# A change to a kernel

A Trainium2 kernel in raw Bass. Each change is traced through the code before it is run; then its result is given, and at the end why.

## The inputs

From the reference program:

~~~python
kernel_name = 'mk_conv_attn_hybrid_d2_conv_nchw256_r2_8558f2'
~~~

The reference program's inputs, by name, type and shape:

~~~text
x: float32 [8, 128, 32, 32]
L0_conv_dw_w: float32 [128, 1, 3, 3]
L0_conv_dw_b: float32 [128]
L0_conv_om_w: float32 [216, 128]
L0_conv_om_b: float32 [216]
L0_conv_vp_w: float32 [128, 128]
L0_conv_vp_b: float32 [128]
L0_conv_op_w: float32 [128, 128]
L1_attn_Wq: float32 [128, 256]
L1_attn_bq: float32 [256]
L1_attn_Wk: float32 [128, 256]
L1_attn_bk: float32 [256]
L1_attn_Wv: float32 [128, 128]
L1_attn_bv: float32 [128]
L1_attn_Wo: float32 [128, 128]
L1_attn_bo: float32 [128]
L1_attn_rel_bias: float32 [8, 65]
L1_attn_ln1_g: float32 [128]
L1_attn_ln1_b: float32 [128]
L1_attn_W_lin: float32 [128, 128]
L1_attn_b_lin: float32 [128]
L1_attn_ln2_g: float32 [128]
L1_attn_ln2_b: float32 [128]
L1_ffn_Wr: float32 [128, 8]
L1_ffn_br: float32 [8]
L1_ffn_ln_g: float32 [8, 128]
L1_ffn_ln_b: float32 [8, 128]
L1_ffn_W1: float32 [8, 128, 512]
L1_ffn_b1: float32 [8, 512]
L1_ffn_W2: float32 [8, 512, 128]
L1_ffn_b2: float32 [8, 128]
~~~

## The kernel

This version passes the check below. Parts that the changes do not touch are left out, as marked.

~~~python
from contextlib import ExitStack
import concourse.bass as bass
from concourse import mybir
ALU = mybir.AluOpType
ACT = mybir.ActivationFunctionType
AX = mybir.AxisListType
F32 = mybir.dt.float32
I32 = mybir.dt.int32
BF16 = mybir.dt.bfloat16
U32 = mybir.dt.uint32
P = 128
IMAGES, SIDE = 8, 32
PIX = SIDE * SIDE
TOK = IMAGES * PIX
CH = 512
HALF = SIDE // 2
NCH = TOK // CH
TPC = CH // P
GROUPS, CG, K = 8, 16, 9
GK = GROUPS * K
WIN5 = 25
PAD3, PAD5 = SIDE + 2, SIDE + 4
HEADS, DK, DV = 8, 32, 16
REACH = 32
QB = 32
QW = QB + 2 * REACH
UB = 4
EXPERTS, HID = 8, 512
HC = HID // P
NEG = -1e9
REGION = TOK + P
BLOCKS = 2 * TOK // P + EXPERTS
# ... lines 33 to 36 left out
NBX = 8
EPS = 1e-5
def sb(nc, st, name, shape, dt=F32):
    return st.enter_context(nc.sbuf_tensor(name, shape, dt))
def ps(nc, st, name, shape=(P, CH), dt=F32):
    return st.enter_context(nc.psum_tensor(name, list(shape), dt))
def sem(nc, st, name):
    return st.enter_context(nc.semaphore(name))
def front(nc, d, X, VP, OM, flag):
    with ExitStack() as st:
# ... lines 47 to 63 left out
        ahead = sb(nc, st, "f_ahead", [P, 1])
# ... lines 65 to 72 left out
        p_dw = [ps(nc, st, f"f_pdw{h}") for h in range(2)]
        p_stat = p_dw[0]
        p_val = [ps(nc, st, f"f_pval{h}") for h in range(2)]
        p_om = [ps(nc, st, f"f_pom{h}") for h in range(4)]
# ... lines 77 to 99 left out
        with nc.Block() as block:
# ... lines 101 to 115 left out
            def _(act):
                act.wait_ge(cleared, 4)
                act.activation(ahead[:], eps[:], ACT.Sqrt)
# ... lines 119 to 122 left out
                def image(n, j):
# ... lines 124 to 130 left out
                    for h in range(2):
                        act.wait_ge(val_done, n * 2 + h + 1)
                        act.activation(
                            VP[:, bass.ds(n, 1), 2 + h * HALF:2 + (h + 1) * HALF, 2:2 + SIDE]
                            .rearrange("p o a b -> p (o a) b"),
                            p_val[h][:].rearrange("p (a b) -> p a b", a=HALF),
# ... lines 137 to 139 left out
            def _(dve):
# ... lines 141 to 144 left out
                for n in range(IMAGES):
                    dve.wait_ge(x_in[n // 2], 32)
                    for h in range(2):
                        last = dve.bn_stats(stats[:, n, h, :], X[:, n * PIX + h * CH:n * PIX + (h + 1) * CH])
                    last.then_inc(folded, 1)
                for n in range(IMAGES):
                    dve.wait_ge(folded, n + 1)
                    last = dve.bn_aggr(mv[:, n, :], stats[:, n, :, :])
                last.then_inc(stat, 1)
# ... lines 154 to 167 left out
                def taps(n, j):
# ... lines 169 to 171 left out
                    for k in range(PT, K):
                        for h in range(2):
                            out = omin[j][:, h * CH:(h + 1) * CH].rearrange("p (a b) -> p a b", a=HALF)
                            src = xnp[j][:, k // 3 + h * HALF:k // 3 + (h + 1) * HALF, k % 3:k % 3 + SIDE]
                            if k == PT:
                                dve.wait_ge(dw_done, n * 2 + h + 1)
                                before = p_dw[h][:].rearrange("p (a b) -> p a b", a=HALF)
# ... lines 179 to 207 left out
            def _(pe):
# ... lines 209 to 217 left out
                def offsets(n, j):
                    if not isinstance(n, int) or n:
                        pe.wait_ge(om_out, n * 4)
                    for q in range(4):
                        pe.wait_ge(tap_done, n * TD + (TD - 1 + q // 2))
                        for t in range(2):
                            last = pe.matmul(p_om[q][:, t * 3 * GK:(t + 1) * 3 * GK],
                                             omin[j][:, (2 * q + t) * P:(2 * q + t + 1) * P], omT[:],
                                             start=True, stop=True)
                        last.then_inc(om_done, 1)
                def image(n, j):
                    pe.wait_ge(normed, n + 1)
                    if not isinstance(n, int) or n:
                        pe.wait_ge(val_out, n * 2)
                    for h in range(2):
                        pe.matmul(p_val[h][:], vpT[:],
                                  xnp[j][:, 1 + h * HALF:1 + (h + 1) * HALF, 1:1 + SIDE],
                                  start=True, stop=True).then_inc(val_done, 1)
                    for h in range(2):
                        if not isinstance(n, int) or n:
                            pe.wait_ge(tap_done, n * TD - TD + h + 1)
                        for k in range(PT):
                            last = pe.matmul(p_dw[h][:], diag[k][:],
                                             xnp[j][:, k // 3 + h * HALF:k // 3 + (h + 1) * HALF,
                                                    k % 3:k % 3 + SIDE],
                                             start=(k == 0), stop=(k == PT - 1))
                        last.then_inc(dw_done, 1)
                    if not isinstance(n, int) or n:
                        offsets(n - 1, 1 - j)
                images(pe, image)
                offsets(IMAGES - 1, 1)
                pe.wait_ge(stat, 6)
                pe.transpose(p_stat[0:1, 0:P], fone[:], ident[:]).then_inc(avg, 1)
def sample_fast(nc, d, X, VP, OM):
    ROWS = 3 * GROUPS * 5
    pool_taps = (1, 5, 8, 12, 15, 19, 22)
    dve_taps = [t for t in range(WIN5) if t not in pool_taps]
    TAPS = dict(a=dve_taps[1::2], b=dve_taps[0::2], c=pool_taps)
    kind = {t: k for k in TAPS for t in TAPS[k]}
    NA, NBT, NC = (len(TAPS[k]) for k in "abc")
    ND = NA + NBT
    LAGS = dict(a=4, c=7)
    CLOSE, TAKE = 11, 14
    ROUNDS = (8, 12, 16)
    with ExitStack() as st:
        ident = sb(nc, st, "s_ident", [P, P], BF16)
        sel = sb(nc, st, "s_sel", [ROWS, 5, P], BF16)
        opT = sb(nc, st, "s_opT", [P, P])
        zero = sb(nc, st, "s_zero", [P, 1])
        MY = sb(nc, st, "s_MY", [P, 3, TPC, GK])
        PR = sb(nc, st, "s_PR", [P, 3, 3, TPC, GK])
        fac = sb(nc, st, "s_fac", [P, 2, 3, TPC, GK])
        rest = sb(nc, st, "s_rest", [P, TPC, 5, GROUPS * 5])
        parts = sb(nc, st, "s_parts", [P, TPC, 5, 3, GROUPS * 5], BF16)
        AT = [sb(nc, st, f"s_AT{j}", [ROWS, 5, CH], BF16) for j in range(2)]
        prod_a = [sb(nc, st, f"s_pa{i}", [P, CH]) for i in range(3)]
        prod_b = [sb(nc, st, f"s_pb{i}", [P, CH]) for i in range(3)]
# ... lines 275 to 286 stand in the diff
        cleared = sem(nc, st, "s_cleared")
        step = sem(nc, st, "s_step")
        sized = sem(nc, st, "s_sized")
        coef = sem(nc, st, "s_coef")
        high = sem(nc, st, "s_high")
        left = sem(nc, st, "s_left")
        mid = sem(nc, st, "s_mid")
        low = sem(nc, st, "s_low")
        turned = sem(nc, st, "s_turned")
        stored = sem(nc, st, "s_stored")
        bc = sem(nc, st, "s_bc")
        mul = sem(nc, st, "s_mul")
        widened = sem(nc, st, "s_widened")
        mul_c = sem(nc, st, "s_mul_c")
        summed = sem(nc, st, "s_summed")
        sum_a = sem(nc, st, "s_sum_a")
        sum_c = sem(nc, st, "s_sum_c")
        outp = sem(nc, st, "s_outp")
        resid = sem(nc, st, "s_resid")
        STEPS = 2
        def known(c):
            return isinstance(c, int)
        def chunks(eng, chunk):
            chunk(0, 0, 0)
            chunk(1, 1, 0)
            with eng.Fori(1, IMAGES - 1) as n:
                chunk(n * 2, 0, n)
                chunk(n * 2 + 1, 1, n)
            chunk(NCH - 2, 0, IMAGES - 1)
            chunk(NCH - 1, 1, IMAGES - 1)
        def window(n, h, t):
            y, x = t // 5, t % 5
            return VP[:, bass.ds(n, 1), h * HALF + y:h * HALF + y + HALF, x:x + SIDE] \
                .rearrange("p o a b -> p (o a) b")
        with nc.Block() as block:
            @block.sync
            def _(sp):
                sp.dma_start(prod_a[0][:, 0:P], d["c_ident"]).then_inc(w_in, 16)
                sp.dma_start(opT[:], d["op_wT"]).then_inc(w_in, 16)
                sp.dma_start(PR[0:ROWS].rearrange("p a b t k -> p (a b t k)")[:, 0:5 * P],
                             d["c_select"].rearrange("r b c -> r (b c)")).then_inc(w_in, 16)
            @block.gpsimd
            def _(pool):
                nc.gpsimd.memset(zero[:], 0.0).then_inc(zeroed, 1)
                def chunk(c, j, n):
                    for t in range(WIN5):
                        if kind[t] == "b" and t != TAPS["b"][0]:
                            b = TAPS["b"].index(t)
                            pool.wait_ge(mul, c * ND + dve_taps.index(t) + 1)
                            if b == 1:
                                if not known(c) or c >= 2:
# ... lines 338 to 344 left out
                        if kind[t] == "c":
                            i = TAPS["c"].index(t)
                            k = (j * NC + i) % 2
                            pool.wait_ge(widened, c * NC + i + 1)
                            if not known(c) or c * NC + i >= 2:
                                pool.wait_ge(sum_c, c * NC + i - 1)
                            nc.gpsimd.tensor_tensor(
                                prod_c[k][:].rearrange("p (a b) -> p a b", a=HALF),
                                wide[k][:].rearrange("p (a b) -> p a b", a=HALF),
                                window(n, j, t), ALU.mult).then_inc(mul_c, 1)
                chunks(pool, chunk)
            @block.scalar
            def _(act):
                act.wait_ge(w_in, 48)
                act.wait_ge(zeroed, 1)
                act.activation(ident[:], prod_a[0][:, 0:P], ACT.Copy)\
                   .then_inc(cast, 1)
                act.activation(sel[:].rearrange("p b c -> p (b c)"),
                               PR[0:ROWS].rearrange("p a b t k -> p (a b t k)")[:, 0:5 * P], ACT.Copy)\
                   .then_inc(cast, 1)
                def factors(c):
                    off = OM[:, bass.ds(c * TPC, TPC), 0:2 * GK].rearrange("p t (a k) -> p a t k", a=2)
                    if not known(c) or c:
                        act.wait_ge(step, c * STEPS)
                    act.activation(fac[:, :, 1], off, ACT.Abs).then_inc(sized, 1)
                    act.activation(fac[:, :, 0], off, ACT.Relu, scale=-1.0)
                    act.activation(fac[:, :, 2], off, ACT.Relu)
                    act.wait_ge(sized, c * 2 + 1)
                    act.activation(fac[:, :, 1], fac[:, :, 1], ACT.Copy, scale=-1.0, bias=1.0).then_inc(sized, 1)
                def take_high(c):
                    act.wait_ge(coef, c * 9 + 9)
                    if not known(c) or c:
                        act.wait_ge(turned, c * 3)
                    for t in range(TPC):
                        act.activation(parts[:, t, :, 0].rearrange("p q (g b) -> p q g b", b=5),
                                       A[:, t].rearrange("p g (q b) -> p q g b", b=5),
                                       ACT.Copy).then_inc(high, 1)
                def clear():
                    act.activation(p_A[:, 0:TPC * GROUPS * WIN5],
                                   zero[:].to_broadcast([P, TPC * GROUPS * WIN5]), ACT.Copy)\
                       .then_inc(cleared, 1)
                def take_mid(c):
                    act.wait_ge(left, c * TPC + TPC)
                    act.activation(parts[:, :, :, 1], rest[:], ACT.Copy).then_inc(mid, 1)
                    clear()
                def store_rows(c, j, r):
                    if r == 0 and (not known(c) or c >= 2):
# ... lines 392 to 398 stand in the diff
                        if ahead and t == 0:
                            take_high(c + 1)
                        if t == 2 and (not known(c) or c + 2 < NCH):
                            factors(c + 2)
                        if ahead and t == 5:
                            take_mid(c + 1)
                        if ahead and t in (13, 16, 20):
                            store_rows(c + 1, 1 - j, (13, 16, 20).index(t))
                        if kind[t] == "c":
                            i = TAPS["c"].index(t)
# ... lines 409 to 415 stand in the diff
                clear()
                take_high(0)
                take_mid(0)
                for r in range(3):
                    store_rows(0, 0, r)
                chunks(act, chunk)
            @block.vector
            def _(dve):
                WEIGHT_STEPS = 13
                def weights(c, k):
                    m = OM[:, bass.ds(c * TPC, TPC), 2 * GK:3 * GK]
                    b = c * STEPS
                    if k == 0:
                        dve.wait_ge(sized, c * 2 + 2)
                        dve.tensor_tensor(MY[:], fac[:, 0],
                                          m.rearrange("p (o t) k -> p o t k", o=1).to_broadcast([P, 3, TPC, GK]),
                                          ALU.mult).then_inc(step, 1)
                    elif k < 4:
                        if k == 1:
                            dve.wait_ge(step, b + 1)
                        q = k - 1
                        ins = dve.tensor_tensor(
                            PR[:, q].rearrange("p r t k -> p r (t k)"), MY[:].rearrange("p r t k -> p r (t k)"),
                            fac[:, 1, q].rearrange("p (o t) k -> p o (t k)", o=1).to_broadcast([P, 3, TPC * GK]),
                            ALU.mult)
                        if q == 2:
                            ins.then_inc(step, 1)
                    else:
                        i = k - 4
                        q, r = i // 3, i % 3
                        v = A.rearrange("p t g (a b) -> p (t g) a b", a=5)[:, :, r:r + 3, q:q + 3]
                        w = PR[:, q, r].rearrange("p t (g a b) -> p (t g) a b", a=3, b=3)
                        if i:
                            dve.wait_ge(coef, c * 9 + i)
                        else:
                            dve.wait_ge(step, b + 2)
                            dve.wait_ge(cleared, c + 1)
                        dve.tensor_tensor(v, v, w, ALU.add).then_inc(coef, 1)
                def split_rest(c):
                    dve.wait_ge(high, c * TPC + TPC)
                    for t in range(TPC):
                        dve.tensor_tensor(rest[:, t].rearrange("p q (g b) -> p q g b", b=5),
                                          A[:, t].rearrange("p g (q b) -> p q g b", b=5),
                                          parts[:, t, :, 0].rearrange("p q (g b) -> p q g b", b=5),
                                          ALU.subtract).then_inc(left, 1)
                def split_low(c):
                    dve.wait_ge(mid, c + 1)
                    dve.tensor_tensor(parts[:, :, :, 2], rest[:], parts[:, :, :, 1], ALU.subtract)\
                       .then_inc(low, 1)
                def multiply(c, n, h, t):
                    dve.wait_ge(bc, c * WIN5 + t + 1)
                    if kind[t] == "a":
                        a = TAPS["a"].index(t)
                        out = prod_a[a % 3]
                        if not known(c) or c * NA + a >= 3:
                            dve.wait_ge(sum_a, c * NA + a - 2)
                    else:
                        b = TAPS["b"].index(t)
                        out = prod_b[b % 3]
                        if b >= 3:
                            dve.wait_ge(summed, c * (NBT - 1) + max(b - 3, 1))
# ... lines 477 to 483 stand in the diff
                    cols = X[:, bass.ds(c * CH, CH)]
                    dve.tensor_tensor(cols, cols, p_out[j][:], ALU.add).then_inc(resid, 1)
                def chunk(c, j, n):
                    for t in range(WIN5):
                        if kind[t] != "c":
                            multiply(c, n, j, t)
                        if not known(c) or c + 1 < NCH:
                            if t == 1:
                                split_rest(c + 1)
                            if t == 5:
                                split_low(c + 1)
                        if (not known(c) or c + 2 < NCH) and 5 <= t < 5 + WEIGHT_STEPS:
                            weights(c + 2, t - 5)
                        if t == TAKE and (not known(c) or c):
                            residual(c - 1, 1 - j)
                dve.wait_ge(cast, 2)
                for k in range(WEIGHT_STEPS):
                    weights(0, k)
                split_rest(0)
                split_low(0)
                for k in range(WEIGHT_STEPS):
                    weights(1, k)
                chunks(dve, chunk)
                residual(NCH - 1, 1)
# ... lines 508 to 534 stand in the diff
                        a = TAPS["a"].index(t)
                        pe.wait_ge(mul, c * ND + dve_taps.index(t) + 1)
                        if a == 0 and (not known(c) or c >= 2):
                            pe.wait_ge(resid, c - 1)
                        pe.matmul(p_out[j][:], opT[:], prod_a[a % 3][:], start=(a == 0), stop=False)\
                          .then_inc(sum_a, 1)
                    else:
                        i = TAPS["c"].index(t)
                        pe.wait_ge(mul_c, c * NC + i + 1)
                        pe.matmul(p_out[j][:], opT[:], prod_c[(j * NC + i) % 2][:], start=False, stop=False)\
                          .then_inc(sum_c, 1)
                def close(c, j):
                    pe.wait_ge(summed, c * (NBT - 1) + (NBT - 1))
                    pe.matmul(p_out[j][:], opT[:], acc[j][:], start=False, stop=True).then_inc(outp, 1)
                def sums_due(c, j, t):
                    for k in "ac":
                        b = t - LAGS[k]
                        if b < 0 and kind[b + WIN5] == k and (not known(c) or c):
                            sum_up(c - 1, 1 - j, b + WIN5)
                        if 0 <= b < WIN5 and kind[b] == k:
                            sum_up(c, j, b)
                def chunk(c, j, n):
                    for t in range(WIN5):
                        spread(c, j, t)
                        sums_due(c, j, t)
                        if t in ROUNDS and (not known(c) or c + 1 < NCH):
                            turn(c + 1, ROUNDS.index(t))
                        if t == CLOSE and (not known(c) or c):
                            close(c - 1, 1 - j)
                for r in range(3):
                    turn(0, r)
                chunks(pe, chunk)
                for t in range(max(LAGS.values())):
                    for k in "ac":
                        b = t + WIN5 - LAGS[k]
                        if b < WIN5 and kind[b] == k:
                            sum_up(NCH - 1, 1, b)
                close(NCH - 1, 1)
def sample_general(nc, d, X, VP, OM, flag):
    TPI = PIX // P
    with ExitStack() as st:
# ... lines 576 to 584 left out
        AGT = sb(nc, st, "g_AGT", [P, TPI, P])
# ... lines 586 to 589 left out
        p_tr = [ps(nc, st, f"g_ptr{i}") for i in range(2)]
        p_s = ps(nc, st, "g_ps", (P, P))
        p_st = ps(nc, st, "g_pst", (P, P))
        p_o = ps(nc, st, "g_po", (P, P))
# ... lines 594 to 610 left out
        with nc.Block() as block:
# ... lines 612 to 675 left out
            def _(act):
                far = act.value_load(flag[0:1, 0:1])
                with act.If(far > 0):
                    with act.Fori(0, IMAGES) as n:
                        for h in range(2):
                            act.wait_ge(vturn, n + 1)
                            act.activation(VT[:, h * 4:h * 4 + 4].rearrange("p m c -> p (m c)"), p_tr[h][:],
                                           ACT.Copy).then_inc(vout, 1)
                        with act.Fori(0, TPI) as t:
# ... lines 685 to 691 left out
                            with act.Fori(0, GROUPS) as g:
                                cg = c * GROUPS + g
                                act.wait_ge(applied, cg)
                                for h in range(2):
                                    act.wait_ge(turned, cg * 2 + h + 1)
                                    act.activation(AGT[:, h * 4:h * 4 + 4].rearrange("p m c -> p (m c)"),
                                                   p_tr[h][:], ACT.Copy).then_inc(moved, 1)
                act.nop()
            @block.tensor
            def _(pe):
                far = pe.value_load(flag[0:1, 0:1])
                with pe.If(far > 0):
                    pe.wait_ge(w_in, 16 * (IMAGES + 5))
                    with pe.Fori(0, IMAGES) as n:
                        pe.wait_ge(image, n + 1)
                        pe.wait_ge(moved, n * (TPI * (2 + 2 * GROUPS)))
                        for m in range(TPI):
                            last = pe.transpose(p_tr[m // 4][:, (m % 4) * P:(m % 4 + 1) * P],
                                                VC[:, m * P:(m + 1) * P], ident[:])
                        last.then_inc(vturn, 1)
                        with pe.Fori(0, TPI) as t:
                            c = n * TPI + t
                            with pe.Fori(0, GROUPS) as g:
# ... lines 715 to 718 left out
                                for m in range(TPI):
                                    last = pe.transpose(p_tr[m // 4][:, (m % 4) * P:(m % 4 + 1) * P],
                                                        AG[:, m * P:(m + 1) * P], ident[:])
                                    if m % 4 == 3:
                                        last.then_inc(turned, 1)
                                pe.wait_ge(moved, c * (2 + 2 * GROUPS) + 2 + 2 * g + 2)
                                for m in range(TPI):
                                    last = pe.matmul(p_s[:, bass.ds(g * CG, CG)], AGT[:, m, :],
                                                     VT[:, m, bass.ds(g * CG, CG)],
                                                     start=(m == 0), stop=(m == TPI - 1))
                                last.then_inc(applied, 1)
# ... lines 730 to 743 left out
def within(c):
    return not isinstance(c, int) or 0 <= c < NCH
# ... lines 746 to 753 left out
def token_norm(nc, d, X, XA, const):
    LAGS = 1
    with ExitStack() as st:
        center, ones, eps = const.center, const.ones, const.eps
        sq = [sb(nc, st, f"n_sq{k}", [P, CH]) for k in range(4)]
        p_c = [ps(nc, st, f"n_pc{k}") for k in range(4)]
        p_v = [ps(nc, st, f"n_pv{k}") for k in range(4)]
# ... lines 761 to 767 left out
        with nc.Block() as block:
# ... lines 769 to 778 left out
            def _(pe):
                pe.wait_ge(w_in, 48)
                def step(s, k, h):
# ... lines 782 to 785 left out
                    if within(s):
                        if some(s, 4):
                            pe.wait_ge(written, s - 3)
                        pe.matmul(p_c[k][:], center[:], X[:, bass.ds(s * CH, CH)], start=True, stop=True)\
                          .then_inc(centered, 1)
                skewed(pe, NCH, LAGS, step, 4, 4)
            @block.scalar
            def _(act):
# ... lines 794 to 807 left out
                skewed(act, NCH, LAGS, step, 4, 4)
            @block.vector
            def _(dve):
                with dve.Fori(0, NCH // 4) as i:
                    for k in range(4):
                        c = i * 4 + k
                        dve.wait_ge(inverted, c * 2 + 2)
                        off = REACH + (k % 2) * CH
                        dve.tensor_tensor(XA[:, bass.ds(i * 2 + k // 2, 1), off:off + CH]
                                          .rearrange("p o w -> p (o w)"), p_c[k][:], sq[k][:],
                                          ALU.mult).then_inc(written, 1)
def attention(nc, d, XA, const):
    PADA = PIX + 2 * REACH
    VW = DV + 1
    NU = TOK // (UB * QB)
    NS = 2 * IMAGES
    US = NU // NS
    NB = US * UB
    NT = HEADS
    NPM = 1
    ROWS = CH + 2 * REACH
    with ExitStack() as st:
# ... lines 830 to 839 left out
        XS = [sb(nc, st, f"a_XS{j}", [P, ROWS]) for j in range(2)]
        Q = [sb(nc, st, f"a_Q{j}", [P, 2, CH]) for j in range(2)]
        KT = [sb(nc, st, f"a_KT{j}", [P, 2, PADA]) for j in range(2)]
        V = [sb(nc, st, f"a_V{j}", [QW, NB, HEADS, VW]) for j in range(2)]
        E = [sb(nc, st, f"a_E{b}", [P, NT, QW]) for b in range(2)]
# ... lines 845 to 848 left out
        OT = [sb(nc, st, f"a_OT{j}", [P, CH]) for j in range(2)]
        p_s = ps(nc, st, "a_ps", (P, 4, CH))
        p_t = ps(nc, st, "a_pt", (P, 2, NT // 2, P))
        p_m = [ps(nc, st, f"a_pm{k}") for k in range(NPM)]
        p_o = ps(nc, st, "a_po")
        toeplitz = nc.dram_tensor("toeplitz", [QB, 4, 2, QW], F32, kind="Internal").ap()
# ... lines 855 to 877 left out
        def plan(s):
            known = isinstance(s, int)
            ahead, keys, out = not known or s + 1 < NS, not known or s + 2 < NS, not known or s > 0
            return ([(0, "q", m, s + 1) for m in range(2)] * ahead + [(1, "k", m, s + 2) for m in range(2)] * keys
                    + [(2, "v", m, s + 1) for m in range(2)] * ahead + [(2, "o", 0, s - 1)] * out
                    + [(3, "v", m, s + 1) for m in range(2, 4)] * ahead)
# ... lines 884 to 890 left out
        def numbered(s, unit=None):
# ... lines 892 to 896 left out
            elif isinstance(s, int) and s == 0:
# ... lines 898 to 903 left out
            for i, item in enumerate(items):
                bank = (n0 + i) % NPM if isinstance(n0, int) else (FIRST + i) % NPM
                here = [x[1] for x in items[:i]]
                at = len(before) + i - NPM
                need = None
                if at >= 0:
                    q = kinds[at] == "q"
                    tail = kinds[at + 1:len(before) + i]
                    back = tail.count("q") if q else len(tail) - tail.count("q")
                    now = (a0 + here.count("q")) if q else (d0 + len(here) - here.count("q"))
                    need = (act_took if q else dve_took, now - back)
# ... lines 915 to 925 left out
        with nc.Block() as block:
# ... lines 927 to 960 left out
            def _(pe):
                pe.wait_ge(w_in, 16 * NW)
                pe.wait_ge(cleared, 6)
                def product(item, number, bank, need, img=None):
                    _, kind, m, s = item
# ... lines 966 to 968 left out
                    if kind in "qk":
                        w = wq if kind == "q" else wk
                        n, h = (img[kind] if img else (s // 2, s % 2))
                        src = XA[:, bass.ds(n, 1), REACH + h * CH:REACH + (h + 1) * CH] \
                            .rearrange("p o w -> p (o w)")
                        last = pe.matmul(out[:], w[:, m, :], src, start=True, stop=True)
                    elif kind == "v":
                        pe.wait_ge(staged, s + 1)
                        j = img["ring"] if img else s % 2
                        for b in range(UB):
                            at = (m * UB + b) * QB
                            last = pe.matmul(out[0:QW, b * P:(b + 1) * P], XS[j][:, at:at + QW], wv[:],
                                             start=True, stop=True)
                    else:
                        pe.wait_ge(ostored, (s + 1) * US)
                        j = (img["ring"] if img else s % 2)
                        last = pe.matmul(out[:], wo[:], OT[j][:], start=True, stop=True)
                    last.then_inc(made, 1)
                def scores(t, place, u, lead):
                    j, kj, hf = place % 2, (place // 2) % 2, place % 2
# ... lines 989 to 994 left out
                    for hh in range(2):
                        for c in range(UB):
                            for r in range(4):
                                rows, blk = slice(r * DK, (r + 1) * DK), u * UB + c
                                at = hf * CH + blk * QB
                                last = pe.matmul(p_s[c * QB:(c + 1) * QB, r, hh * QW:(hh + 1) * QW],
                                                 Q[j][rows, hh, blk * QB:(blk + 1) * QB],
                                                 KT[kj][rows, hh, at:at + QW], start=True, stop=True)
                    last.then_inc(scored, 1)
                def turn(t, u):
                    for b in range(2):
                        for k in range(NT // 2):
# ... lines 1007 to 1010 left out
                            last = pe.transpose(p_t[0:QW, b, k, :], E[u % 2][:, o, :], ident[:])
                        last.then_inc(turned, 1)
                def mix(t, place, u):
                    j = place % 2
# ... lines 1015 to 1019 left out
                    for o in range(HEADS):
                        for c in range(UB):
                            hh, r = o // 4, o % 4
                            last = pe.matmul(p_o[c * QB:(c + 1) * QB, o * VW:(o + 1) * VW],
                                             PT[u % 2][:, r * 2 + hh, c * QB:(c + 1) * QB],
                                             V[j][:, u * UB + c, o, :], start=True, stop=True)
                    last.then_inc(mixed, 1)
# ... lines 1027 to 1035 left out
                def body(s, place, n=None):
                    loop = n is not None
                    known = isinstance(s, int)
                    if loop:
                        img = dict(q=(n + (place % 2), (place + 1) % 2), k=(n + 1, place % 2))
                    for u in range(US):
                        t = s * US + u
                        if not known or t + 1 < NU:
                            nxt = (u + 1) // US
                            lead = None
                            if nxt:
                                _, dn, an = start(s)
                                lead = (an + 2, dn + (2 if not known or s + 2 < NS else 0))
                            scores(t + 1, (place + nxt) % 4, (u + 1) % US, lead)
                        if not known or t >= 2:
                            turn_out(t - 2, u)
                        due = numbered(s, u)
                        def make(x):
                            if loop:
                                product(*x, img=dict(img, ring=(place + 1) % 2))
# ... lines 1056 to 1059 left out
                        turn(t, u)
                        for x in due[1:2]:
                            make(x)
                        if not known or t >= 1:
                            if u == 1:
                                pe.wait_ge(dve_took, start(s)[1])
                            mix(t - 1, place if u else (place - 1) % 4, (u - 1) % US)
# ... lines 1067 to 1075 left out
            def _(act):
# ... lines 1077 to 1088 left out
                def copy_pt(t, u):
# ... lines 1090 to 1092 left out
                    act.activation(PT[u % 2][:, NT // 2:, :], p_t[0:QW, 1], ACT.Copy).then_inc(pt_act, 1)
                def copy_out(t, place, u):
                    act.wait_ge(oturned, t + 1)
                    act.activation(OT[place % 2][:, u * P:(u + 1) * P],
                                   p_o[:, HEADS * VW:HEADS * VW + P], ACT.Copy).then_inc(ostored, 1)
# ... lines 1098 to 1101 left out
                def body(s, place, n=None):
                    known = isinstance(s, int)
                    for u in range(US):
                        t = s * US + u
                        if not known or t >= 2:
                            copy_out(t - 2, place if u >= 2 else (place - 1) % 4, (u - 2) % US)
                        for x in numbered(s, u):
                            if x[0][1] == "q":
                                take(*x, (place + 1) % 2)
                        if not known or t + 1 < NU:
# ... lines 1112 to 1117 left out
            def _(dve):
                dve.wait_ge(w_in, 16 * NW)
                dve.wait_ge(cleared, 6)
                def stage(s, ring, n, h):
                    dve.tensor_copy(XS[ring][:], XA[:, bass.ds(n, 1), h * CH:h * CH + ROWS]
                                    .rearrange("p o w -> p (o w)")).then_inc(staged, 1)
                def take(item, number, bank, need, ring, kj, kh, n, h):
                    _, kind, m, s = item
                    dve.wait_ge(made, number + 1)
                    if kind == "k":
                        at = REACH + kh * CH
                        dve.tensor_scalar(KT[kj][:, m, at:at + CH], p_m[bank][:], bk[:, m:m + 1], None,
                                          ALU.add).then_inc(dve_took, 1)
                    elif kind == "v":
# ... lines 1132 to 1135 left out
                    else:
                        cols = XA[:, bass.ds(n, 1), REACH + h * CH:REACH + (h + 1) * CH] \
# ... lines 1138 to 1140 left out
                def soft(t, place, u):
                    which = 0 if (place % 2, u) == (0, 0) else 2 if (place % 2, u) == (1, US - 1) else 1
# ... lines 1143 to 1175 left out
                def body(s, place, n=None):
                    known = isinstance(s, int)
                    n_ = s // 2 if known else n
                    for u in range(US):
                        t = s * US + u
                        if not known or t + 1 < NU:
                            soft(t + 1, (place + (u + 1) // US) % 4, (u + 1) % US)
                        for x in numbered(s, u):
                            if x[0][1] != "q":
                                take(*x, (place + 1) % 2, (place // 2 + 1) % 2, place % 2,
                                     n_ if place % 2 else n_ - 1, (place + 1) % 2)
                        copy_pt(t, u)
                        if not known or t >= 1:
                            scale(t - 1, u - 1)
                        if u == US - 1 and (not known or s + 2 < NS):
                            stage(s + 2, place % 2, n_ + 1, place % 2)
# ... lines 1192 to 1195 left out
def feed_forward(nc, d, X, XA, const):
    LAGS = 4
    with ExitStack() as st:
# ... lines 1199 to 1203 left out
        sq1 = [sb(nc, st, f"l_sq1{k}", [P, CH]) for k in range(2)]
        sq2 = [sb(nc, st, f"l_sq2{k}", [P, CH]) for k in range(2)]
        xs = [sb(nc, st, f"l_xs{k}", [P, CH]) for k in range(2)]
        y = [sb(nc, st, f"l_y{k}", [P, CH]) for k in range(2)]
        z = [sb(nc, st, f"l_z{k}", [P, CH]) for k in range(2)]
        p_c1 = [ps(nc, st, f"l_pc1{k}") for k in range(2)]
        p_c2 = [ps(nc, st, f"l_pc2{k}") for k in range(2)]
        p_v1 = ps(nc, st, "l_pv1")
        p_v2 = ps(nc, st, "l_pv2")
        p_l = ps(nc, st, "l_pl")
# ... lines 1214 to 1222 left out
        with nc.Block() as block:
# ... lines 1224 to 1228 left out
            def _(pe):
# ... lines 1230 to 1232 left out
                def step(s, k, h):
# ... lines 1234 to 1259 left out
                    if within(c):
                        if some(c, 2):
                            pe.wait_ge(scaled[0], c - 1)
                        pe.matmul(p_c1[k][:], center[:],
                                  XA[:, bass.ds(h, 1), REACH + k * CH:REACH + (k + 1) * CH]
                                  .rearrange("p o w -> p (o w)"), start=True, stop=True)\
                          .then_inc(centered[0], 1)
                skewed(pe, NCH, LAGS, step, 2, LAGS + 2)
            @block.scalar
            def _(act):
# ... lines 1270 to 1298 left out
                skewed(act, NCH, LAGS, step, 2, LAGS + 2)
            @block.vector
            def _(dve):
# ... lines 1302 to 1304 left out
                def step(s, k, h):
                    c = s - 4
                    if within(c):
# ... lines 1308 to 1311 left out
                        cols = X[:, bass.ds(c * CH, CH)]
# ... lines 1313 to 1325 left out
                skewed(dve, NCH, LAGS, step, 2, LAGS + 2)
def dispatch(nc, d, X, const, ew, table, slots):
    NT = 2 * TPC
    GRP = IMAGES
    NR = 23
    with ExitStack() as st:
# ... lines 1332 to 1344 left out
        spread = [sb(nc, st, f"m_spread{h}", [P, 2, NT]) for h in range(2)]
# ... lines 1346 to 1361 left out
        at = sb(nc, st, "m_at", [P, NT, EXPERTS])
# ... lines 1363 to 1372 left out
        p_t = [[ps(nc, st, f"m_pt{h}{q}") for q in range(2)] for h in range(2)]
        p_r = [ps(nc, st, f"m_pr{h}") for h in range(2)]
        p_b = ps(nc, st, "m_pb")
# ... lines 1376 to 1401 left out
        with nc.Block() as block:
# ... lines 1403 to 1447 left out
            def _(pe):
                def front(g):
# ... lines 1450 to 1452 left out
                    for q in range(2):
                        for t in range(TPC):
                            last = pe.transpose(p_t[h][q][:, t * P:(t + 1) * P], tile(g, q * TPC + t), ident[:])
                        last.then_inc(turned, 1)
# ... lines 1457 to 1460 left out
                    for t in range(NT):
                        last = pe.matmul(p_r[h][:, t * EXPERTS:(t + 1) * EXPERTS], tile(g, t), wrc[:],
                                         start=True, stop=True)
                    last.then_inc(judged, 1)
# ... lines 1465 to 1479 left out
                for e in range(EXPERTS):
                    for q in range(HC):
                        last = pe.matmul(p_b[:, e * HC + q:e * HC + q + 1], ew.w1[:, e, q * P:(q + 1) * P],
                                         ew.lnb[:, e:e + 1], start=True, stop=True)
                last.then_inc(counted, 1)
            @block.scalar
            def _(act):
                act.preload_act_table_set("natural_log_exp_and_others")
                act.wait_ge(cleared, 6)
                for g in range(GRP):
                    h = g % 2
                    act.wait_ge(noted, g * 3 + 3)
                    act.activation(inv[h][:], spread[h][:], ACT.Ln).then_inc(logged, 1)
# ... lines 1493 to 1507 left out
            def _(dve):
# ... lines 1509 to 1511 left out
                def note(g):
# ... lines 1513 to 1523 left out
                    dve.tensor_scalar(spread[h][:, 0], mv[h][:, :, 1], EPS, None, ALU.add)
                    dve.tensor_scalar(spread[h][:, 1], mv[h][:, :, 1], 1.0 + EPS, EPS * EPS, ALU.mult, ALU.add)\
# ... lines 1526 to 1556 left out
                def place_rows(g):
# ... lines 1558 to 1574 left out
                    dve.tensor_tensor(at[:], src[:], cnt[:, 1], ALU.subtract).then_inc(route, 1)
                    dve.tensor_tensor(base_row[:], total[:], region[:], ALU.add).then_inc(route, 1)
                    dve.wait_ge(route, r + 16)
                    dve.tensor_tensor(at[:], at[:], base_row[:].rearrange("p (o e) -> p o e", o=1)
# ... lines 1579 to 1581 left out
                    dve.tensor_tensor(at[:], at[:], cnt[:, 0], ALU.add).then_inc(route, 1)
                    for c in range(2):
                        dve.wait_ge(route, r + 19 + 2 * c)
                        dve.tensor_tensor(wpos[:], at[:], hot[:, c], ALU.mult).then_inc(route, 1)
# ... lines 1586 to 1648 left out
def experts(nc, const, ew, table, slots, picks):
    with ExitStack() as st:
# ... lines 1651 to 1657 left out
        p_x = [ps(nc, st, f"e_px{j}") for j in range(2)]
        p_h = [ps(nc, st, f"e_ph{j}") for j in range(2)]
        p_y = [ps(nc, st, f"e_py{j}") for j in range(2)]
# ... lines 1661 to 1672 left out
        with nc.Block() as block:
# ... lines 1674 to 1702 left out
            def _(pe):
# ... lines 1704 to 1706 left out
                def first(b, j):
                    pe.wait_ge(x_out, b + 1)
                    pe.wait_ge(w_out, b + 1)
                    for q in range(HC):
                        last = pe.matmul(p_h[j % 2][:, q * P:(q + 1) * P], w1s[j % 2][:, q, :], xT[j % 2][:],
                                         start=True, stop=True)
                    last.then_inc(up, 1)
                def second(b, j):
# ... lines 1715 to 1718 left out
                    for q in range(HC):
                        last = pe.matmul(p_y[j % 2][:, 0:P], hT[j % 2][:, q, :],
                                         w2[:, bass.ds(e, 1), q * P:(q + 1) * P].rearrange("p o h -> p (o h)"),
                                         start=(q == 0), stop=(q == HC - 1))
                    last.then_inc(down, 1)
                def step(s, j, i, lo=0, hi=BLOCKS):
                    if hi:
                        turn_x(s, j, i)
                    for back, stage in ((1, first), (2, second)):
                        if back >= lo and (not isinstance(s, int) or 0 <= s - back < BLOCKS):
                            stage(s - back, (j - back) % NBX)
# ... lines 1730 to 1737 left out
            def _(act):
                def scale_out(b, j):
                    act.wait_ge(biased, b + 1)
                    act.activation(yw[j][:], yb[j][:], ACT.Copy, scale=rows[j][:, P + 1:P + 2])\
# ... lines 1742 to 1762 left out
            def _(dve):
# ... lines 1764 to 1777 left out
                def step(s, j):
                    for back, stage in ((0, copy_x), (0, copy_w), (2, add_bias)):
                        if not isinstance(s, int) or 0 <= s - back < BLOCKS:
                            stage(s - back, (j - back) % NBX)
# ... lines 1782 to 1788 left out
def combine(nc, const, ew, X, picks, out):
    NB = 3
    with ExitStack() as st:
        y = [[sb(nc, st, f"c_y{c}{j}", [P, TPC, P]) for j in range(NB)] for c in range(2)]
        o = [sb(nc, st, f"c_o{j}", [P, CH]) for j in range(NB)]
        p_t = [ps(nc, st, f"c_pt{j}") for j in range(NB)]
        y_in, stored, base = ew.loaded[:NB], ew.loaded[NB:2 * NB], 16 * (BLOCKS // NBX)
# ... lines 1796 to 1798 left out
        with nc.Block() as block:
            @block.sync
            def _(sp):
                for c in range(NCH):
                    j = c % NB
                    if c >= NB:
                        sp.wait_ge(turned, c - NB + 1)
                    for k in range(2):
                        src = picks[k * TOK + c * CH:k * TOK + (c + 1) * CH, :]
                        sp.dma_start(y[k][j][:], src.rearrange("(t p) c -> p t c", p=P)).then_inc(y_in[j], 16)
            @block.vector
            def _(dve):
                for c in range(NCH + 1):
                    if c < NCH:
                        j = c % NB
                        dve.wait_ge(y_in[j], base + 32 * (c // NB + 1))
                        dve.tensor_tensor(y[0][j][:], y[0][j][:], y[1][j][:], ALU.add).then_inc(both, 1)
                    if c:
                        b = c - 1
                        dve.wait_ge(turned, b + 1)
                        if b >= NB:
                            dve.wait_ge(stored[b % NB], base + 16 * (b // NB))
                        dve.tensor_tensor(o[b % NB][:], p_t[b % NB][:], X[:, b * CH:(b + 1) * CH], ALU.add)\
                           .then_inc(added, 1)
            @block.tensor
            def _(pe):
                for c in range(NCH):
                    j = c % NB
                    pe.wait_ge(both, c + 1)
                    if c >= NB:
                        pe.wait_ge(added, c - NB + 1)
                    for t in range(TPC):
                        last = pe.transpose(p_t[j][:, t * P:(t + 1) * P], y[0][j][:, t, :], const.ident[:])
                    last.then_inc(turned, 1)
            @block.scalar
            def _(act):
                for c in range(NCH):
                    act.wait_ge(added, c + 1)
                    act.dma_start(out[c // 2, :, (c % 2) * CH:(c % 2 + 1) * CH], o[c % NB][:])\
                       .then_inc(stored[c % NB], 16)
                for j in range(NB):
                    act.wait_ge(stored[j], base + 16 * len(range(j, NCH, NB)))
def program(nc, d, out, dbg=None):
    with ExitStack() as st:
        X = sb(nc, st, "X", [P, TOK])
# ... lines 1844 to 1853 left out
        with ExitStack() as st1:
# ... lines 1855 to 1860 left out
            slots = nc.dram_tensor("slots", [SLOTS, ROW], F32, kind="Internal").ap()
            picks = nc.dram_tensor("picks", [2 * TOK + PADS * P, P], F32, kind="Internal").ap()
# ... lines 1863 to 1868 left out
def arrays_of(inp):
# ... lines 1870 to 1885 left out
    sel = np.zeros((3, GROUPS, 5, 5, P), np.float32)
    for g_ in range(GROUPS):
        for b in range(5):
            sel[:, g_, b, b, g_ * CG:(g_ + 1) * CG] = 1
    n["c_select"] = sel.reshape(3 * GROUPS * 5, 5, P)
# ... lines 1891 to 1912 left out
    n["c_dest"] = (np.arange(TOK, dtype=np.int32).reshape(NCH // 2, 2 * TPC, P).transpose(2, 0, 1)[:, :, None]
# ... lines 1914 to 1925 left out
def kernel(**inputs):
# ... lines 1927 to 1931 left out
    d = {k: nc.dram_tensor("in_" + k, list(a.shape), mybir.dt.from_np(a.dtype), kind="ExternalInput").ap()
         for k, a in arrays.items()}
    out = nc.dram_tensor("out", [IMAGES, P, PIX], F32, kind="ExternalOutput").ap()
# ... lines 1935 to 1937 left out
~~~

## The check

Each version is built for the chip and then run in the instruction-level simulator with its race detector on. The run must end, and the outputs must be finite and agree with the reference within bounds. A version can fail by a data race, a semaphore race, a deadlock, NaN or inf, wrong values, a read of memory that it has not written, or a refusal by the build. The simulator fills memory that was never written with NaN and refuses most reads of bytes that still belong to an earlier tile.

## Change 1, to the kernel above

~~~diff
--- before.py
+++ after.py
@@ -275,12 +275,15 @@
         prod_c = [sb(nc, st, f"s_pc{i}", [P, CH]) for i in range(2)]
         wide = [sb(nc, st, f"s_wide{i}", [P, CH]) for i in range(2)]
         acc = [sb(nc, st, f"s_acc{j}", [P, CH]) for j in range(2)]
-        NB = 3
+        NB = 4
+        ORDER = [x for u in range(WIN5) for x in [("spread", u)] + ([("turn", ROUNDS.index(u))] if u in ROUNDS else [])]
+        bank_of = {x: i % NB for i, x in enumerate(ORDER)}
         p_A = ps(nc, st, "s_A", (P, 2 * CH))
         A = p_A[:, 0:TPC * GROUPS * WIN5].rearrange("p (t g w) -> p t g w", t=TPC, g=GROUPS)
         p_bc = [ps(nc, st, f"s_pbc{i}") for i in range(NB)]
         p_out = [ps(nc, st, f"s_pout{j}") for j in range(2)]
-        p_tr = ps(nc, st, "s_ptr", (P, 2, CH), BF16)
+        def turns(r):
+            return p_bc[bank_of["turn", r]][:].bitcast(BF16).rearrange("p (q w) -> p q w", q=2)
         w_in = sem(nc, st, "s_w_in")
         zeroed = sem(nc, st, "s_zeroed")
         cast = sem(nc, st, "s_cast")
@@ -392,7 +395,7 @@
                         act.wait_ge(bc, (c - 1) * WIN5)
                     act.wait_ge(turned, c * 3 + r + 1)
                     q, w = 2 * r, min(2, 5 - 2 * r)
-                    act.activation(AT[j][:, q:q + w], p_tr[0:ROWS, 0:w], ACT.Copy).then_inc(stored, 1)
+                    act.activation(AT[j][:, q:q + w], turns(r)[0:ROWS, 0:w], ACT.Copy).then_inc(stored, 1)
                 def chunk(c, j, n):
                     for t in range(WIN5):
                         ahead = not known(c) or c + 1 < NCH
@@ -409,7 +412,7 @@
                             act.wait_ge(bc, c * WIN5 + t + 1)
                             if not known(c) or c * NC + i >= 2:
                                 act.wait_ge(mul_c, c * NC + i - 1)
-                            act.activation(wide[(j * NC + i) % 2][:], p_bc[t % NB][:], ACT.Copy)\
+                            act.activation(wide[(j * NC + i) % 2][:], p_bc[bank_of["spread", t]][:], ACT.Copy)\
                                .then_inc(widened, 1)
                 factors(0)
                 factors(1)
@@ -477,7 +480,7 @@
                         elif not known(c) or c:
                             dve.wait_ge(summed, c * (NBT - 1) + b - 2)
                     dve.tensor_tensor(out[:].rearrange("p (a b) -> p a b", a=HALF),
-                                      p_bc[t % NB][:].rearrange("p (a b) -> p a b", a=HALF),
+                                      p_bc[bank_of["spread", t]][:].rearrange("p (a b) -> p a b", a=HALF),
                                       window(n, h, t), ALU.mult).then_inc(mul, 1)
                 def residual(c, j):
                     dve.wait_ge(outp, c + 1)
@@ -508,27 +511,37 @@
             @block.tensor
             def _(pe):
                 pe.wait_ge(cast, 2)
+                def free(c, place):
+                    at, chunk = place - NB, c
+                    if at < 0:
+                        at, chunk = at + len(ORDER), c - 1
+                        if known(c) and chunk < 0:
+                            return
+                    kind_, b = ORDER[at]
+                    if kind_ == "turn":
+                        if known(c) and chunk + 1 >= NCH:
+                            free(chunk, at)
+                        else:
+                            pe.wait_ge(stored, (chunk + 1) * 3 + b + 1)
+                    elif kind[b] == "c":
+                        pe.wait_ge(widened, chunk * NC + TAPS["c"].index(b) + 1)
+                    else:
+                        pe.wait_ge(mul, chunk * ND + dve_taps.index(b) + 1)
                 def turn(c, r):
                     if r == 0:
                         pe.wait_ge(low, c + 1)
-                    if not known(c) or c * 3 + r:
-                        pe.wait_ge(stored, c * 3 + r)
+                    if not known(c) or c:
+                        free(c - 1, ORDER.index(("turn", r)))
                     for q in range(2 * r, min(2 * r + 2, 5)):
                         for t in range(TPC):
-                            last = pe.transpose(p_tr[0:ROWS, q % 2, t * P:(t + 1) * P],
+                            last = pe.transpose(turns(r)[0:ROWS, q % 2, t * P:(t + 1) * P],
                                                 parts[:, t, q].rearrange("p a b -> p (a b)"), ident[:])
                     last.then_inc(turned, 1)
                 def spread(c, j, t):
                     if t % 10 == 0:
-                        pe.wait_ge(stored, c * 3 + t // 10 + 1)
-                    b = t - NB if t >= NB else max(u for u in range(WIN5) if u % NB == t)
-                    back = 0 if t >= NB else 1
-                    if not known(c) or c >= back:
-                        if kind[b] == "c":
-                            pe.wait_ge(widened, c * NC + (TAPS["c"].index(b) + 1 - back * NC))
-                        else:
-                            pe.wait_ge(mul, c * ND + (dve_taps.index(b) + 1 - back * ND))
-                    pe.matmul(p_bc[t % NB][:], sel[:, t % 5, :], AT[j][:, t // 5, :],
+                        pe.wait_ge(stored, 3 if known(c) and c == 0 else c * 3 + t // 10 + 1)
+                    free(c, ORDER.index(("spread", t)))
+                    pe.matmul(p_bc[bank_of["spread", t]][:], sel[:, t % 5, :], AT[j][:, t // 5, :],
                               start=True, stop=True).then_inc(bc, 1)
                 def sum_up(c, j, t):
                     if kind[t] == "a":
~~~

### Trace

1. The diff, hunk by hunk.
- Setup: `NB` goes from 3 to 4. `ORDER` and `bank_of` number 25 spreads and 3 turns. `p_tr` is removed, and `turns(r)` is a bf16 view of a `p_bc` bank.
- `store_rows`: reads `turns(r)` instead of `p_tr`.
- ACT tap copy: the `p_bc` index becomes `bank_of["spread", t]`.
- DVE multiply: the same index change.
- PE: new `free(c, place)` derives waits on `stored`, `widened` or `mul`. `turn` loses its `stored` wait and calls `free`. `spread` calls `free`, and for chunk 0 it waits `stored` 3.

2. `ORDER` by hand, with `ROUNDS = (8, 12, 16)`:
- spreads 0..8 take places 0..8, and turn 0 takes 9.
- spreads 9..12 take 10..13, and turn 1 takes 14.
- spreads 13..16 take 15..18, and turn 2 takes 19.
- spreads 17..24 take 20..27.
The length is 28 = 7 × 4, so `i % NB` continues evenly from one chunk into the next. This matches PE issue order: `chunk` does `spread(c, j, t)` first and then `turn` for t in `ROUNDS`.

3. Does PSUM fit? `p_A` is (P, 1024) fp32, 4 KiB, 2 banks. Four `p_bc` make 4 banks and two `p_out` make 2. The total is 8, the number of banks per partition that the Trainium skill's PSUM page gives. Before, the sum was 2+3+2+1 = 8 as well.

4. Shape of `turns(r)`: 512 fp32 become 1024 bf16, split as q=2, w=512. That is the old `p_tr` layout. The transposes write rows 0:120 in runs of 128 bf16 starting at even offsets. Each run begins on a 4-byte boundary and has even length, so every element lands at its own address. ACT reads `[0:ROWS, 0:w]` with w = 2, 2, 1, all written by that turn. For r=2 only q=4 exists, at `q % 2` = 0, and w is 1.

5. Prologue: are the three `turn(0, r)` calls safe with no bank wait? Their places 9, 14 and 19 give banks 1, 2 and 3, which are distinct. Before spread 0, PE waits `stored` >= 3, reached after ACT's `store_rows(0, 0, r)` for r = 0, 1, 2. Those are issued before `chunks(act, chunk)` and need only `turned` 1, 2, 3. So spreads 1, 2 and 3, which reuse banks 1..3 while `free` returns early (`chunk < 0`), are covered by that wait of 3.

6. First trip, c = 0, early places.
- Spread 4, place 4: the predecessor is place 0, spread 0, kind b, so `mul` >= 1.
- Spread 5: the predecessor is spread 1, kind c, so `widened` >= 1. ACT reaches tap 1 once `bc` >= 2, which holds.
- Spread 8: the predecessor is spread 4, a `mul` wait met by DVE once it has multiplied tap 4.
- Turn (1, 0) at t=8: `free(0, 9)` has predecessor place 5, spread 5, so `widened` >= 2. ACT supplies it at its t=5, after `take_mid(1)`. It also waits `low` >= 2, from `split_low(1)` at DVE t=5.
- Spread 9, place 10: predecessor spread 6. Spread 10, place 11: predecessor spread 7, with `stored` >= 3 here. Spread 11, place 12: predecessor spread 8, kind c, so `widened` >= 3, done by ACT at t=8.
All of these waits point at work that needs only earlier spreads.

7. Spread 12, place 13. The predecessor is place 9, `("turn", 0)`. In `free`, `chunk + 1` = 1 < 16, so PE executes `pe.wait_ge(stored, (chunk + 1) * 3 + b + 1)`, which is `stored` >= 4. At this point `stored` is 3. Who makes the fourth increment? Only `store_rows(1, 1, 0)`, which ACT issues at `if ahead and t in (13, 16, 20)`, so in its t=13 iteration.

8. Can ACT reach t=13? At t=12, `kind[12]` is "c" because `pool_taps = (1, 5, 8, 12, 15, 19, 22)`. ACT therefore first runs `act.wait_ge(bc, c * WIN5 + t + 1)`, which is `bc` >= 13. `bc` is incremented only by the spread matmuls. Spreads 0..11 give 12, and the thirteenth increment is spread 12 itself, held behind `stored` >= 4. PE waits for ACT's t=13, and ACT's t=12 waits for PE's spread 12.

9. Is there another way out? An engine's waits sit in its own in-order program, so the later `store_rows` cannot pass the earlier wait. The TensorE page allows only a weight load to be pulled ahead of matmuls in flight, and no matmul overtakes another. No other engine increments `stored` or `bc`. DVE finishes tap 11 and then stops at tap 13 for `bc` >= 14. Pool waits for `widened` 4, for tap 12. Nothing breaks the cycle. In the old code spread 12 waited only for tap 9's `mul`, since the turns had a bank of their own and the `stored` wait came in turn 1, after spread 12.

10. The other two turn reuses.
- Spread 16, place 18, predecessor turn 1: `stored` >= 5 from ACT's t=16. Before it ACT needs tap 15's `bc` 16, which spread 15 gives. No cycle.
- Spread 20, place 23, predecessor turn 2: `stored` >= 6 from ACT's t=20. Before it stands tap 19, needing `bc` 20 from spread 19. No cycle.
So only the pair of turn 0 and spread 12 closes a loop.

11. Middle and last trips. In the `Fori`, the same equation reads `stored` >= 3c+4 against `bc` >= 25c+13, the same cycle. For c = 15, `free(15, 13)` recurses into `free(15, 9)` and waits for spread 5, kind c, `widened` 15·7+2 = 107, which would be met. That trip is never reached.

12. Wrap-around reuse: spread 0 of chunk 1 has predecessor place 24, spread 21, kind a. The wait is `mul` >= `dve_taps.index(21)` + 1 from chunk 0, correctly offset. No race is found in the waits themselves, as each names the true last reader of its bank.

13. Weighing. Shapes, banks and reuse order hold. The one fault lies on every schedule of the `sample_fast` path: in chunk 0, PE at spread 12 and ACT at tap 12 wait on each other. No wrong read precedes it on the printed lines. The forecast is a deadlock.

Verdict before the run: it deadlocks (chance of passing: 3 in 100).

### Result

The version deadlocked.

~~~text
DeadlockException: Deadlock detected!
simulate(): machine quiescent with 40 timeline(s) still parked — deadlock:
  core 0 I-1276: parked on SemWait { wait: SyncWait { sync_type: semaphore, id: 132, ant_name: Some("s_bc"), wait_mode: sem_ge_imm, wait_value: Some(13), wait_reg: None }, receive_overhead_ns: 4 }
  core 0 I-1713: parked on SemWait { wait: SyncWait { sync_type: semaphore, id: 132, ant_name: Some("s_bc"), wait_mode: sem_ge_imm, wait_value: Some(14), wait_reg: None }, receive_overhead_ns: 11 }
  core 0 I-2664: parked on SemWait { wait: SyncWait { sync_type: semaphore, id: 131, ant_name: Some("s_stored"), wait_mode: sem_ge_imm, wait_value: Some(4), wait_reg: None }, receive_overhead_ns: 29 }
~~~

## Trying a fix

Steps 7 and 8 found it: `s_stored` 4 is PE at spread 12, `s_bc` 13 is ACT at tap 12, and `s_bc` 14 is DVE at tap 13, merely downstream. The repair must drain turn 0 before ACT's tap 12 wait; moving the first `store_rows` to t=12 does.

~~~diff
--- before.py
+++ after.py
@@ -406,6 +406,6 @@
                         if ahead and t == 5:
                             take_mid(c + 1)
-                        if ahead and t in (13, 16, 20):
-                            store_rows(c + 1, 1 - j, (13, 16, 20).index(t))
+                        if ahead and t in (12, 16, 20):
+                            store_rows(c + 1, 1 - j, (12, 16, 20).index(t))
                         if kind[t] == "c":
                             i = TAPS["c"].index(t)
~~~

At t=12 `store_rows` now precedes the tap copy. It needs `turned` 3c+4, which PE gives after spread 8, and past `bc` counts, so `stored` 3c+4 frees spread 12. The stores at 16 and 20 already precede any wait on spreads 16 and 20. Counts and PSUM use stay the same. The remaining risk is a fault hidden behind the deadlock, such as a race over a shared bank or a wait in the last trip; none shows in the printed lines. Chance of passing: 90 in 100.

The patched version passed the check.

The run confirms that with the first store at ACT's t=12, ahead of the `bc` wait of tap 12, the loop is gone and no hidden fault shows in the simulator; the patched version was not run on a chip. This cures the fault and keeps the shared banks. Stores at t=9, 10 or 11 would also precede that wait. The "must" of the try is too wide: moving the turn to a later place in `ORDER` could be another kind of repair, and it is untested.

## Why change 1 failed

Two in-order programs deadlock when each must pass its own wait before it can make the increment that the other awaits. The rule comes from the code. Before the change `p_tr` was apart from the `p_bc` banks, so spread 12 waited only for tap 9's `mul`. The Trainium skill's page on debugging hangs lists unsatisfiable semaphore waits as a cause of hangs, so a chip would hang too (not run).

The trace in hindsight. The cause named is the real one; steps 7 and 8 decided it, and both hold. The places 9, 13, 14, 18, 19 and 23, the 107 of step 11, and `dve_taps.index(21)` = 15, kind a, come out the same when recounted. Step 9's claim that nothing else increments `stored` or `bc` rests on printed lines; part of the Pool program is left out. Steps 10 and 12 had found the other reuses sound. The patched version keeps those waits unchanged and ran clean in the simulator, which agrees with them.

To carry over. When a buffer with its own storage is folded into a shared rotation, find for each new reuse wait the instruction that increments it, and check that the engine issuing it does not first wait, directly or through another engine, for the held instruction or for anything behind it in the held engine's program.
